# A change to a kernel

A Trainium2 kernel in raw Bass. Each change is traced through the code before it is run; then its result is given, and at the end why.

## The inputs

From the reference program:

~~~python
kernel_name = 'mk_seq_postln_d1_jaxref_r8_88af9b'
_drawn_inputs = setup_inputs
def setup_inputs(seed: int=0):
    np.random.seed(seed)
    _w = jnp.asarray
    def _L0_attn_setup():
        import jax, jax.numpy as jnp
        import numpy as np
        N_HEADS = 16
        MODEL_DIM = 128
        INPUT_DIM = 128
        HEAD_DIM = MODEL_DIM // N_HEADS
        key = jax.random.key(seed)
        k_x, k_wq, k_bq, k_wo, k_bo = jax.random.split(key, 5)
        B, S = (2, 256)
        x = jax.random.normal(k_x, (B, S, INPUT_DIM), dtype=jnp.float32)
        lim1 = 1.0 / np.sqrt(INPUT_DIM)
        w_qkv = jax.random.uniform(k_wq, (INPUT_DIM, 3 * MODEL_DIM), minval=-lim1, maxval=lim1, dtype=jnp.float32)
        b_qkv = jax.random.uniform(k_bq, (3 * MODEL_DIM,), minval=-lim1, maxval=lim1, dtype=jnp.float32)
        lim2 = 1.0 / np.sqrt(MODEL_DIM)
        w_out = jax.random.uniform(k_wo, (MODEL_DIM, MODEL_DIM), minval=-lim2, maxval=lim2, dtype=jnp.float32)
        b_out = jax.random.uniform(k_bo, (MODEL_DIM,), minval=-lim2, maxval=lim2, dtype=jnp.float32)
        return {'x': x, 'w_qkv': w_qkv, 'b_qkv': b_qkv, 'w_out': w_out, 'b_out': b_out}
    _L0_attn_in = _L0_attn_setup()
    def _L0_ffn_setup():
        import jax, jax.numpy as jnp
        import numpy as np
        D_MODEL, FF_DIM = (128, 256)
        N_SHARED, N_ROUTED, TOP_K = (1, 8, 2)
        BATCH, SEQ = (2, 256)
        key = jax.random.key(seed)
        ks = jax.random.split(key, 8)
        init = lambda k, shape: jax.random.normal(k, shape, jnp.float32) * 0.02
        x = jax.random.normal(ks[0], (BATCH, SEQ, D_MODEL), jnp.float32)
        Wg = init(ks[1], (D_MODEL, N_ROUTED))
        Ws1 = init(ks[2], (D_MODEL, FF_DIM))
        Ws3 = init(ks[3], (D_MODEL, FF_DIM))
        Ws2 = init(ks[4], (FF_DIM, D_MODEL))
        We1 = init(ks[5], (N_ROUTED, D_MODEL, FF_DIM))
        We3 = init(ks[6], (N_ROUTED, D_MODEL, FF_DIM))
        We2 = init(ks[7], (N_ROUTED, FF_DIM, D_MODEL))
        return {'x': x, 'Wg': Wg, 'Ws1': Ws1, 'Ws3': Ws3, 'Ws2': Ws2, 'We1': We1, 'We3': We3, 'We2': We2}
    _L0_ffn_in = _L0_ffn_setup()
    _d = {'L0_attn_x': _L0_attn_in['x'], 'L0_attn_w_qkv': _L0_attn_in['w_qkv'], 'L0_attn_b_qkv': _L0_attn_in['b_qkv'], 'L0_attn_w_out': _L0_attn_in['w_out'], 'L0_attn_b_out': _L0_attn_in['b_out'], 'L0_ffn_Wg': _L0_ffn_in['Wg'], 'L0_ffn_Ws1': _L0_ffn_in['Ws1'], 'L0_ffn_Ws3': _L0_ffn_in['Ws3'], 'L0_ffn_Ws2': _L0_ffn_in['Ws2'], 'L0_ffn_We1': _L0_ffn_in['We1'], 'L0_ffn_We3': _L0_ffn_in['We3'], 'L0_ffn_We2': _L0_ffn_in['We2']}
    _x0 = _d['L0_attn_x']
    _d['L0_attn_x'] = jax.random.normal(jax.random.fold_in(jax.random.key(seed), 1), (8, 512, 128), dtype=_x0.dtype)
    del _x0
    return _d
def setup_inputs(seed=0):
    import zlib
    import numpy as np
    out = dict(_drawn_inputs(seed))
    spreads = {}
    factors = {'L0_attn_w_qkv': 3.569,
     'L0_attn_b_qkv': 6.055,
     'L0_attn_w_out': 3.353,
     'L0_ffn_Wg': 8.0,
     'L0_ffn_Ws1': 8.0,
     'L0_ffn_Ws3': 8.0,
     'L0_ffn_Ws2': 8.0,
     'L0_ffn_We1': 8.0,
     'L0_ffn_We3': 8.0,
     'L0_ffn_We2': 8.0}
    for name, (base, spread) in spreads.items():
        noise = np.random.default_rng([zlib.crc32(name.encode()), seed]).standard_normal(out[name].shape)
        drawn = base * np.exp(spread * noise) if base else spread * noise
        out[name] = jnp.asarray(drawn.astype(out[name].dtype))
    for name, factor in factors.items():
        out[name] = (out[name] * factor).astype(out[name].dtype)
    return out
~~~

## The kernel

This version passes the check below. Parts that the changes do not touch are left out, as marked.

~~~python
from collections import namedtuple
from contextlib import ExitStack
import concourse.bass as bass
from concourse import mybir
F32 = mybir.dt.float32
F32R = mybir.dt.float32r
BF16 = mybir.dt.bfloat16
I32 = mybir.dt.int32
ALU = mybir.AluOpType
ACT = mybir.ActivationFunctionType
AX = mybir.AxisListType
P = 128
EPS = 1e-5
TOP_K = 2
class Jobs:
    def __init__(self, batches):
        self.quads = 4 * batches
        self.batches = batches
# ... lines 19 to 26 left out
        self.period = self.index["mT", 12] - self.index["mT", 8]
    def at(self, b, i, at):
        inner = not isinstance(b, int)
        s = 4 * b + i if not inner else 8
# ... lines 31 to 47 stand in the diff
        if at == 7 and i == 1 and (inner or 1 <= b <= self.batches):
            kinds.append("oT")
        return kinds
    def number(self, kind, b, i):
        if isinstance(b, int):
            return self.index[kind, 4 * b + i]
        return b * self.period + (self.index[kind, 8 + i] - 2 * self.period)
def layer(nc, x, w_qkv, b_qkv, w_out, b_out, wg, ws1, ws3, ws2, we1, we3, we2, out):
    B, S, D = x.shape
    E, _, F = we1.shape
    NC = 16
    HD = D // NC
    NCH = S // P
# ... lines 61 to 63 left out
    KR = 6 * HD
    KM = KR + 2
    HALF = P // 2
# ... lines 67 to 70 left out
    ROW = D + 2
# ... lines 72 to 74 left out
    jobs = Jobs(B)
# ... lines 76 to 79 left out
    with ctx:
        def sb(name, shape, dt=F32):
            return ctx.enter_context(nc.sbuf_tensor(name, shape, dt))
        def psum(name, shape):
            return ctx.enter_context(nc.psum_tensor(name, shape, F32))
        def sem(name):
            return ctx.enter_context(nc.semaphore(name))
# ... lines 87 to 105 left out
        ident = sb("ident", [P, P])
# ... lines 107 to 110 left out
        qkr = sb("qkr", [P, 2, 4, 32])
        parts = sb("parts", [P, 4, 6, 32], BF16)
# ... lines 113 to 119 stand in the diff
        pv_sb = sb("pv_sb", [P, 512])
        rden = sb("rden", [P, NCH, 4])
        vals = sb("vals", [P, NCH, 4, 4, HD])
        valsT = sb("valsT", [P, 512])
        xres = sb("xres", [P, NCH, D])
        res = sb("res", [P, NCH, D])
        stats = sb("stats", [P, NCH, 6])
# ... lines 127 to 132 stand in the diff
        rows = sb("rows", [P, NCH, TOP_K, ROW])
        ids_i = sb("ids_i", [P, NCH, TOP_K], I32)
# ... lines 135 to 137 left out
        tmp = sb("tmp", [P, NCH, E])
        hot = sb("hot", [P, TOP_K, NCH, E])
        both = sb("both", [P, NCH, E])
# ... lines 141 to 156 stand in the diff
        sel = sb("sel", [P, TOP_K, NCH, E])
        slot = sb("slot", [P, TOP_K, NCH])
        slot_i = sb("slot_i", [P, TOP_K, NCH], I32)
        all_ends = sb("all_ends", [P, B, E])
# ... lines 161 to 167 stand in the diff
        scoreB = psum("scoreB", [P, 2, 512])
        pvp = psum("pvp", [P, 512])
        shared = psum("shared", [P, 512])
# ... lines 171 to 176 left out
        cleared = sem("cleared")
        ones_set = sem("ones_set")
# ... lines 179 to 181 left out
        job_ready = sem("job_ready")
        job_read = sem("job_read")
# ... lines 184 to 186 left out
        stack_loaded = [sem("stack_loaded0"), sem("stack_loaded1")]
# ... lines 188 to 193 stand in the diff
        exp_done = sem("exp_done")
# ... lines 195 to 202 left out
        rstd_done = sem("rstd_done")
        x1_done = sem("x1_done")
        x1_stored = sem("x1_stored")
# ... lines 206 to 221 stand in the diff
            eng.wait_ge(s, value)
            if not isinstance(value, int) and eng.engine in ALONE:
                eng.sem_inc(passed, 1)
        def head_b(at):
            return at // 2 ^ 1
        def has(b, i, ahead):
            return not isinstance(b, int) or 0 <= 4 * b + i + ahead < QUADS
        def finishing(b):
            return not isinstance(b, int) or 1 <= b <= B
        def routing(b):
            return not isinstance(b, int) or 2 <= b <= B
# ... lines 233 to 240 left out
        def choose(dve, b, at):
            def done(n):
                dve.wait_ge(route_step, ROUTE_STEPS * b + n)
            def per_tile(ap):
                return ap[:, :, None].broadcast_to([P, NCH, E])
            experts = iota_e[:, None, :].broadcast_to([P, NCH, E])
            if at == 0:
# ... lines 248 to 255 stand in the diff
            elif at == 2:
                done(4)
                dve.scalar_tensor_tensor(tmp[:], tmp[:], float(E), experts, ALU.mult, ALU.add) \
                   .then_inc(route_step, 1)
                done(5)
                dve.tensor_reduce(pick[:], tmp[:], AX.X, ALU.min).then_inc(route_step, 1)
# ... lines 262 to 266 left out
            elif at == 4:
                done(8)
                dve.tensor_reduce(top[:, 1, :], g2[:], AX.X, ALU.max).then_inc(route_step, 1)
                done(9)
                dve.tensor_tensor(tmp[:], g2[:], per_tile(top[:, 1, :]), ALU.is_lt).then_inc(route_step, 1)
            elif at == 5:
                done(10)
                dve.scalar_tensor_tensor(tmp[:], tmp[:], float(E), experts, ALU.mult, ALU.add) \
# ... lines 275 to 373 stand in the diff
            for j in range(TOP_K):
                pool.tensor_copy(rows[:, :, j, 0:D], x1[:]).then_inc(rows_done, 1)
            need(pool, ids_done, b)
            pool.tensor_copy(rows[:, :, :, D].bitcast(I32), ids_i[:]).then_inc(rows_done, 1)
# ... lines 378 to 392 stand in the diff
            if kind == "xT":
                pe.wait_ge(x_loaded[i % 2], 16 * (2 * b + 2 + i // 2 + 1))
                ins = pe.transpose(shared[:, 0:P], xin[:, i % 2, :], ident[:])
            elif kind == "qkv":
# ... lines 397 to 399 left out
                if has(b, i, 4):
                    pe.matmul(shared[:, 0:P], wq[:], xT[:, i, :], start=True, stop=True)
                    ins = pe.matmul(shared[:, P:2 * P], wk[:], xT[:, i, :], start=True, stop=True)
                if has(b, i, 1):
                    for h in range(4):
                        for low in range(4):
                            ins = pe.matmul(shared[32 * low:32 * low + 32, 2 * P + 32 * h:2 * P + 32 * h + 32],
                                            xT[:, (i + 1) % 4, 32 * h:32 * h + 32],
# ... lines 408 to 415 stand in the diff
                    ins = pe.transpose(shared[:, c * P:(c + 1) * P], pv_sb[:, c * P:(c + 1) * P], ident[:])
            elif kind == "oT":
                for c in range(NCH):
                    ins = pe.transpose(shared[:, c * P:(c + 1) * P],
                                       vals[:, c].rearrange("p g h d -> p (g h d)"), ident[:])
            elif kind == "proj":
                pe.wait_ge(w_loaded, 16 * 7)
                for c in range(NCH):
                    ins = pe.matmul(shared[:, c * P:(c + 1) * P], valsT[:, c * P:(c + 1) * P], w_o[:],
                                    start=True, stop=True)
            elif kind == "x1T":
                pe.wait_ge(x1_done, b)
                for c in range(NCH):
                    ins = pe.transpose(shared[:, c * P:(c + 1) * P], x1[:, c, :], ident[:])
            elif kind == "counts":
                pe.wait_ge(route_step, ROUTE_STEPS * (b - 2) + CHOSEN)
                ins = count_rows(pe, shared)
            elif kind == "gate":
                for c in range(NCH):
                    ins = pe.matmul(shared[:, c * E:(c + 1) * E], x1T[:, c * P:(c + 1) * P], w_g[:],
                                    start=True, stop=True)
            ins.then_inc(job_ready, 1)
        def act_job(act, kind, b, i):
# ... lines 439 to 442 left out
            elif kind == "qkv":
                if has(b, i, 4):
# ... lines 445 to 447 left out
                    for k in range(2):
                        last = act.activation(qk32[:, k].rearrange("p h t -> p (h t)"), shared[:, k * P:(k + 1) * P],
                                              ACT.Identity, bias=bq[:, k:k + 1])
                if has(b, i, 1):
                    need(act, v_ready, q + 1)
# ... lines 453 to 458 stand in the diff
                act.activation(x1T[:], shared[:], ACT.Copy).then_inc(job_read, 1)
            elif kind == "gate":
                need(act, route_step, ROUTE_STEPS * (b - 2) + 1)
                act.activation(ge[:].rearrange("p t e -> p (t e)"), shared[:, 0:NCH * E], ACT.Exp,
                               scale=-1.0).then_inc(job_read, 1)
        def dve_job(dve, kind, b, i):
            q = 4 * b + i
            dve.wait_ge(job_ready, jobs.number(kind, b, i) + 1)
            if kind == "valsT":
                bank = shared[:].rearrange("p (q h c) -> p q h c", q=NCH, h=4)
                dve.wait_ge(job_read, jobs.number(kind, b, i))
                dve.reciprocal(rden[:], bank[:, :, :, HD]).then_inc(rden_done, 1)
                dve.wait_ge(rden_done, q - 1)
                if i == 2:
                    if not isinstance(b, int) or b >= 1:
                        dve.wait_ge(job_ready, jobs.number("oT", b, 1) + 1)
# ... lines 475 to 486 stand in the diff
                dve.tensor_tensor(res[:], shared[:].rearrange("p (q d) -> p q d", d=D), xres[:], ALU.add) \
                   .then_inc(job_read, 1)
# ... lines 489 to 518 stand in the diff
                sp.dma_start(x1_perm[b - 1, low], x1[32 * low:32 * low + 32]).then_inc(x1_stored, 16)
# ... lines 520 to 549 left out
        def attention_sync(sp):
# ... lines 551 to 580 left out
            def stage(b, i):
# ... lines 582 to 589 left out
                                 parts[:].rearrange("p h s t -> p (h s) t")).then_inc(parts_stored, 16)
# ... lines 591 to 597 stand in the diff
                    if has(b, i, -1):
                        need(sp, b_ready, 16 * q)
                    st = (i + 3) % 4
                    if isinstance(b, int) and n < 4:
                        sp.wait_ge(ones_set, n + 1)
# ... lines 603 to 625 left out
        def attention_gpsimd(pool):
# ... lines 627 to 636 left out
            def columns_of_blanks():
                pool.wait_ge(cleared, CLEARS)
                pool.memset(v[:, :, :, :, HD:HD + 1], 1.0).then_inc(blank_done, 1)
                pool.memset(blank[:, D:D + 1].bitcast(I32), 2 * TOP_K * TILES * P).then_inc(blank_done, 1)
            def clear_slots(n):
                pool.wait_ge(blank_done, 2)
                pool.dma_start(slots_dram[n * 8 * P:(n + 1) * 8 * P, :].rearrange("(p r) d -> p r d", p=P),
                               blank[:, None, :].broadcast_to([P, 8, ROW])).then_inc(scattered, 16)
# ... lines 645 to 655 stand in the diff
                    need(pool, parts_stored, 16 * n)
                    need(pool, split_done, n)
                    high, mid, low = parts[:, :, 0::5], parts[:, :, 1:5:3], parts[:, :, 2:4]
# ... lines 659 to 661 left out
                    pool.tensor_tensor(rest, full, high, ALU.subtract).then_inc(split_step, 1)
# ... lines 663 to 665 left out
                    pool.tensor_tensor(low, rest, mid, ALU.subtract).then_inc(split_done, 1)
                if isinstance(b, int) and q == -4:
                    columns_of_blanks()
                if has(b, i, 1):
                    need(pool, job_read, jobs.number("qkv", b, i) + 1)
                    need(pool, pv_done, q)
                    pool.wait_ge(w_loaded, 16 * 7)
                    pool.tensor_tensor(v[:, (i + 1) % 2, :, :, 0:HD], v_raw[:],
# ... lines 674 to 679 stand in the diff
                    need(pool, xr_loaded, 64 * b)
                    pool.tensor_tensor(xres[:], xres[:], b_o[:, None, :].broadcast_to([P, NCH, D]), ALU.add) \
                        .then_inc(xres_done, 1)
                if isinstance(b, int) and -1 <= q < SLOTS // 8 - 1:
# ... lines 684 to 686 left out
                if isinstance(b, int) and b == 1 and i == 3:
                    pool.wait_ge(scattered, CLEARED)
# ... lines 689 to 705 stand in the diff
            act.activation(wk[:].rearrange("p (d c) -> p c d", d=HD), w_raw[:, :, 1, :], ACT.Copy).then_inc(wk_done, 1)
            def stage(b, i):
                q = 4 * b + i
                if has(b, i, -2):
                    act.wait_ge(pv_done, q - 1)
                    if has(b, i, -3):
                        bb, ii = (b, i - 1) if i else (b - 1, 3)
                        act.wait_ge(job_ready, jobs.number("valsT", bb, ii) + 1)
                    act.activation(pv_sb[:], pvp[:], ACT.Copy).then_inc(pv_copied, 1)
                for j in range(4):
                    for u in range(2):
                        for c in range(2):
                            if has(b, i, 0):
                                act.wait_ge(b_ready, 16 * q + 4 * j + 2 * u + c + 1)
                                if j == 0 and u == 0 and c == 0:
                                    need(act, pv_done, q - 1)
# ... lines 722 to 728 stand in the diff
            act.wait_ge(pv_done, QUADS)
            act.wait_ge(job_ready, jobs.number("valsT", B, 0) + 1)
            act.activation(pv_sb[:], pvp[:], ACT.Copy).then_inc(pv_copied, 1)
        def attention_vector(dve):
# ... lines 733 to 738 left out
            def stage(b, i):
                q = 4 * b + i
# ... lines 741 to 781 stand in the diff
            pe.wait_ge(setup, 2)
            def stage(b, i):
# ... lines 784 to 786 left out
                def score_a(at, c):
                    if has(b, i, 2):
# ... lines 789 to 792 left out
                        ins = pe.matmul(scoreA[:, at % 2, c], qs[row:row + KR, st, j // 2, qc * P:(qc + 1) * P],
# ... lines 794 to 858 left out
        fmr = lb([4])
# ... lines 860 to 868 stand in the diff
        y2_rows = y2_dram[1:1 + TOP_K * TILES * P, :].rearrange("(b p c j) d -> b p (c j d)", p=P, c=NCH, j=TOP_K)
# ... lines 870 to 873 left out
        counts_read = sem("counts_read")
# ... lines 875 to 925 left out
        def moe_gpsimd(pool):
            pool.wait_ge(pv_done, QUADS)
            pool.iota(block_no_i[:], pattern=[[0, 1]], base=0, channel_multiplier=1).then_inc(late_const, 1)
            pool.memset(turn[:], 1.0).then_inc(late_const, 1)
# ... lines 930 to 938 stand in the diff
                need(pool, norm_done, 4 * n)
                pool.tensor_tensor(frs[:], fve[:], half[:], ALU.pow).then_inc(frs_done, 1)
                need(pool, frs_done, n + 1)
                pool.tensor_tensor(fmr[:], fneg[:], frs[:], ALU.mult).then_inc(fmr_done, 1)
# ... lines 943 to 956 left out
        def moe_sync(sp):
# ... lines 958 to 966 left out
            def block(g, r):
# ... lines 968 to 971 left out
                if exists(k, r):
                    at = NBUF * g.odd + r
                    sp.dma_start(eb[:, at, :], slots_dram[bass.ds(n * P, P), :]).then_inc(block_loaded[at], 16)
# ... lines 975 to 978 left out
                sp.wait_ge(out_stored[slot], 16 * (B // 2))
# ... lines 980 to 1013 stand in the diff
                                             ALU.mult).then_inc(owner_done, 1)
                    dve.wait_ge(owner_done, 1)
                    dve.tensor_reduce(owner[:], passed_ends[:].rearrange("p b e -> p (b e)"), AX.X, ALU.add) \
# ... lines 1017 to 1282 left out
~~~

## The check

Each version is built for the chip and then run in the instruction-level simulator with its race detector on. The run must end, and the outputs must be finite and agree with the reference within bounds. A version can fail by a data race, a semaphore race, a deadlock, NaN or inf, wrong values, a read of memory that it has not written, or a refusal by the build. The simulator fills memory that was never written with NaN and refuses most reads of bytes that still belong to an earlier tile. The race detector takes semaphore waits and drains, with what follows from them, as order. Queue order serves between TensorE's matmuls and transposes, except in the row-tile case below; on another engine it does not order a compute instruction's write after an earlier compute instruction's read, whatever the distance. It also counts as data races, when nothing orders them, two engines on one PSUM bank and 32-partition quadrant, reads included; two matmuls from different row tiles of one tiling mode into one bank and quadrant; and two Pool instructions in which different Q7 cores both read or both write the same 16 partitions, the cores being counted from each operand's start partition. A wait on an engine's compute instruction covers its earlier compute instructions. Most reads of SBUF or PSUM bytes last written under another tensor's name are refused, padding included.

## Change 1, to the kernel above

~~~diff
--- before.py
+++ after.py
@@ -31,17 +31,17 @@
         kinds = []
         if at == 0 and i == 2 and (inner or 1 <= b <= self.batches):
             kinds.append("proj")
-        if at == 5 and i == 3 and (inner or 1 <= b <= self.batches):
+        if at == 1 and i == 3 and (inner or 1 <= b <= self.batches):
             kinds.append("x1T")
-        if at == 1 and (inner or 0 <= s + 1 < self.quads):
+        if at == 2 and (inner or 0 <= s + 1 < self.quads):
             kinds.append("mT")
-        if at == 2 and i == 1 and (inner or 2 <= b <= self.batches):
+        if at == 7 and i == 0 and (inner or 2 <= b <= self.batches):
             kinds.append("counts")
         if at == 3 and (inner or 0 <= s - 2 < self.quads):
             kinds.append("valsT")
         if at == 4 and (inner or s + 4 < self.quads):
             kinds.append("xT")
-        if at == 7 and i == 3 and (inner or 1 <= b <= self.batches):
+        if at == 5 and i == 3 and (inner or 1 <= b <= self.batches):
             kinds.append("gate")
         if at == 6 and (inner or s + 4 < self.quads or 0 <= s + 1 < self.quads):
             kinds.append("qkv")
@@ -113,7 +113,9 @@
         qs = sb("qs", [P, 4, 2, 512], BF16)
         ks = sb("ks", [P, 4, 2, 512], BF16)
         mx = sb("mx", [P, 2, 4, NCH])
-        m2 = sb("m2", [16, 2, P], BF16)
+        mh = sb("mh", [P, 16], BF16)
+        ms = sb("ms", [P, 2, 16])
+        m2 = sb("m2", [32, P], BF16)
         v_raw = sb("v_raw", [P, 4, NCH, HD])
         v = sb("v", [P, 2, 4, NCH, 32])
         prob = sb("prob", [P, 2, 4, NCH, 512])
@@ -127,6 +129,7 @@
         mv = sb("mv", [P, NCH, 2])
         veps = sb("veps", [P, NCH])
         half = sb("half", [P, NCH])
+        minus = sb("minus", [P, NCH])
         rstd = sb("rstd", [P, NCH])
         x1 = sb("x1", [P, NCH, D])
         x1T = valsT
@@ -141,16 +144,14 @@
         top = sb("top", [P, TOP_K, NCH])
         pick = sb("pick", [P, NCH])
         tot = sb("tot", [P, NCH])
-        before = sb("before", [P, NCH, E])
-        count = sb("count", [P, E, NCH])
-        cum = sb("cum", [P, E, NCH])
+        places = sb("places", [P, (NCH + 1) * E])
         fits = sb("fits", [P, E, NCH])
-        held = sb("held", [P, E])
-        held2 = sb("held2", [P, E])
-        room = sb("room", [P, E])
+        held = sb("held", [P, NCH + 1, E])
+        base = sb("base", [P, E])
         shift = sb("shift", [P, E])
-        shift2 = sb("shift2", [P, E])
+        opened = sb("opened", [P, E])
         more = sb("more", [P, E])
+        first = sb("first", [P, E])
         ends = sb("ends", [P, E])
         end = sb("end", [P, 1])
         pos = sb("pos", [P, NCH, E])
@@ -161,7 +162,6 @@
         iota_i = sb("iota_i", [P, E], I32)
         iota_e = sb("iota_e", [P, E])
         limits = sb("limits", [P, NCH])
-        after_tile0 = sb("after_tile0", [P, E, NCH])
         ones = sb("ones", [P, P])
         lower = sb("lower", [P, P])
         scoreA = psum("scoreA", [P, 2, 2, 512])
@@ -188,6 +188,7 @@
         a_ready = sem("a_ready")
         max_done = sem("max_done")
         msplit_step = sem("msplit_step")
+        msplit_done = sem("msplit_done")
         m_loaded = sem("m_loaded")
         v_ready = sem("v_ready")
         b_ready = sem("b_ready")
@@ -206,16 +207,20 @@
         rows_done = sem("rows_done")
         const_done = sem("const_done")
         route_step = sem("route_step")
+        weigh_step = sem("weigh_step")
         ids_done = sem("ids_done")
         scattered = sem("scattered")
         CLEARED = 16 * (SLOTS // 8)
-        CONSTS = 11
+        CONSTS = 9
         high_done = sem("high_done")
         low_done = sem("low_done")
         SPLITS = [(QUADS - 2, at) for at in (1, 3, 5, 7)] + [(QUADS - 1, at) for at in (1, 3, 5, 6, 7)]
-        ROUTE_STEPS = 44
+        TOPS = 9
         CHOSEN = 14
-        PLACED = 38
+        ROUTE_STEPS = 31
+        CHOOSE_AT = {(3, 6): 0, (3, 7): 1, (0, 0): 2, (0, 1): 3, (0, 2): 4, (0, 4): 5, (0, 5): 6}
+        PLACE_AT = {(1, 0): 0, (1, 1): 1, (1, 2): 2, (1, 4): 3, (1, 5): 4, (1, 6): 5, (1, 7): 6, (2, 5): 7, (2, 6): 8,
+                    (2, 7): 9}
         def need(eng, s, value):
             if isinstance(value, int) and value <= 0:
                 return
@@ -248,8 +253,9 @@
                 dve.tensor_scalar(tmp[:], ge[:], 1.0, None, ALU.add).then_inc(route_step, 1)
                 done(1)
                 dve.reciprocal(g[:], tmp[:]).then_inc(route_step, 1)
+            elif at == 1:
                 done(2)
-            elif at == 1:
+                need(dve, weigh_step, 4 * b)
                 dve.tensor_reduce(top[:, 0, :], g[:], AX.X, ALU.max).then_inc(route_step, 1)
                 done(3)
                 dve.tensor_tensor(tmp[:], g[:], per_tile(top[:, 0, :]), ALU.is_lt).then_inc(route_step, 1)
@@ -275,99 +281,93 @@
                    .then_inc(route_step, 1)
                 done(11)
                 dve.tensor_reduce(pick[:], tmp[:], AX.X, ALU.min).then_inc(route_step, 1)
-            elif at == 6:
+            else:
                 done(12)
                 dve.tensor_tensor(hot[:, 1], experts, per_tile(pick[:]), ALU.is_equal).then_inc(route_step, 1)
                 done(13)
                 dve.tensor_tensor(both[:], hot[:, 0], hot[:, 1], ALU.add).then_inc(route_step, 1)
-            else:
-                dve.tensor_tensor(tot[:], top[:, 0, :], top[:, 1, :], ALU.add).then_inc(route_step, 1)
-                done(15)
-                dve.reciprocal(tot[:], tot[:]).then_inc(route_step, 1)
-                done(16)
-                need(dve, scattered, CLEARED + 16 * NCH * TOP_K * b)
-                dve.scalar_tensor_tensor(rows[:, :, :, D + 1].rearrange("p t j -> p j t"), top[:],
-                                         1.0 / (1 + TOP_K), tot[:, None, :].broadcast_to([P, TOP_K, NCH]),
-                                         ALU.mult, ALU.mult).then_inc(route_step, 1)
-        def read_counts(dve, b, bank, read):
-            dve.wait_ge(route_step, ROUTE_STEPS * b + 17)
-            dve.tensor_copy(before[:], bank[:, 0:NCH * E].rearrange("p (t e) -> p t e", e=E)) \
-               .then_inc(route_step, 1)
-            dve.wait_ge(route_step, ROUTE_STEPS * b + 18)
-            dve.tensor_copy(count[:], bank[:, NCH * E:2 * NCH * E].rearrange("p (t e) -> p e t", e=E)) \
-               .then_inc(read, 1)
+        def read_counts(dve, bank, read):
+            dve.tensor_copy(places[:], bank[:, 0:(NCH + 1) * E]).then_inc(read, 1)
         def read_counts_job(dve, b):
-            n = jobs.number("counts", b, 1)
+            n = jobs.number("counts", b, 0)
             dve.wait_ge(job_ready, n + 1)
-            read_counts(dve, b - 2, shared, job_read)
+            read_counts(dve, shared, job_read)
             dve.wait_ge(job_read, n + 1)
         def place(dve, b, at):
             def done(n):
                 dve.wait_ge(route_step, ROUTE_STEPS * b + n)
-            def per_expert(ap):
-                return ap[:, :, None].broadcast_to([P, E, NCH])
-            def by_tile(ap):
-                return ap[:, None, :].broadcast_to([P, NCH, E])
+            def by_tile(ap, tiles=NCH):
+                return ap[:, None, :].broadcast_to([P, tiles, E])
+            beyond = places[:, 0:NCH * E].rearrange("p (t e) -> p t e", e=E)
+            after = places[:, NCH * E:(NCH + 1) * E]
             if at == 0:
-                dve.tensor_tensor_scan(cum[:].rearrange("p e t -> p (e t)"),
-                                       after_tile0[:].rearrange("p e t -> p (e t)"),
-                                       count[:].rearrange("p e t -> p (e t)"), 0.0, ALU.mult, ALU.add) \
+                dve.tensor_tensor(pos[:], beyond, by_tile(base[:]), ALU.add).then_inc(route_step, 1)
+                dve.tensor_tensor(fits[:], after[:, :, None].broadcast_to([P, E, NCH]),
+                                  limits[:, None, :].broadcast_to([P, E, NCH]), ALU.is_gt).then_inc(route_step, 1)
+            elif at == 1:
+                done(16)
+                dve.tensor_reduce(more[:], fits[:], AX.X, ALU.add).then_inc(route_step, 1)
+            elif at == 2:
+                done(17)
+                dve.tensor_tensor_scan(ends[:], ones[:, 0:E], more[:], end[:, 0:1], ALU.mult, ALU.add) \
                    .then_inc(route_step, 1)
-                dve.tensor_tensor(fits[:], per_expert(room[:]), limits[:, None, :].broadcast_to([P, E, NCH]),
-                                  ALU.add).then_inc(route_step, 1)
-                done(19)
-                dve.tensor_tensor(held2[:], held[:], cum[:, :, NCH - 1], ALU.add).then_inc(route_step, 1)
-                done(21)
-                dve.tensor_tensor(fits[:], per_expert(held2[:]), fits[:], ALU.is_gt).then_inc(route_step, 1)
+                dve.scalar_tensor_tensor(held[:], by_tile(more[:], NCH + 1), -float(P), by_tile(after, NCH + 1),
+                                         ALU.mult, ALU.add).then_inc(route_step, 1)
+            elif at == 3:
+                done(18)
+                dve.tensor_tensor(first[:], ends[:], more[:], ALU.subtract).then_inc(route_step, 1)
+                dve.tensor_copy(end[:], ends[:, E - 1:E]).then_inc(route_step, 1)
+            elif at == 4:
+                done(20)
+                dve.scalar_tensor_tensor(shift[:], first[:], float(P), base[:], ALU.mult, ALU.subtract) \
+                   .then_inc(route_step, 1)
+                dve.tensor_copy(all_ends[:, bass.ds(b, 1), :], ends[:, None, :]).then_inc(route_step, 1)
+            elif at == 5:
                 done(22)
-                dve.tensor_reduce(more[:], fits[:], AX.X, ALU.add).then_inc(route_step, 1)
-                dve.tensor_tensor(cum[:], cum[:], count[:], ALU.subtract).then_inc(route_step, 1)
-            elif at == 1:
-                done(23)
-                dve.tensor_tensor_scan(ends[:], ones[:, 0:E], more[:], 0.0, ALU.mult, ALU.add) \
+                dve.scalar_tensor_tensor(tmp[:], beyond, 0.0, by_tile(shift[:]), ALU.is_ge, ALU.mult) \
                    .then_inc(route_step, 1)
+                dve.scalar_tensor_tensor(opened[:], more[:], 0.0, shift[:], ALU.is_gt, ALU.mult) \
+                   .then_inc(route_step, 1)
+            elif at == 6:
                 done(24)
-                dve.tensor_tensor(cum[:], cum[:], per_expert(held[:]), ALU.add).then_inc(route_step, 1)
-                done(25)
-                dve.tensor_scalar(ends[:], ends[:], end[:, 0:1], None, ALU.add).then_inc(route_step, 1)
+                dve.tensor_tensor(pos[:], pos[:], tmp[:], ALU.add).then_inc(route_step, 1)
+                dve.scalar_tensor_tensor(base[:], more[:], float(P), base[:], ALU.mult, ALU.add) \
+                   .then_inc(route_step, 1)
+            elif at == 7:
                 done(26)
-                dve.tensor_tensor(pos[:], before[:], cum[:].rearrange("p e t -> p t e"), ALU.add) \
-                   .then_inc(route_step, 1)
-            elif at == 2:
-                done(27)
-                dve.tensor_tensor(shift2[:], ends[:], more[:], ALU.subtract).then_inc(route_step, 1)
-                done(28)
-                dve.tensor_tensor(tmp[:], pos[:], by_tile(room[:]), ALU.is_ge).then_inc(route_step, 1)
-                done(29)
-                dve.scalar_tensor_tensor(shift2[:], shift2[:], float(P), room[:], ALU.mult, ALU.subtract) \
-                   .then_inc(route_step, 1)
-                done(30)
-                dve.tensor_tensor(pos[:], pos[:], by_tile(shift[:]), ALU.add).then_inc(route_step, 1)
-                done(31)
-                dve.tensor_tensor(shift2[:], shift2[:], shift[:], ALU.subtract).then_inc(route_step, 1)
-            elif at == 3:
-                done(33)
-                dve.tensor_tensor(tmp[:], tmp[:], by_tile(shift2[:]), ALU.mult).then_inc(route_step, 1)
-                done(34)
-                dve.tensor_tensor(pos[:], pos[:], tmp[:], ALU.add).then_inc(route_step, 1)
-                done(35)
                 dve.tensor_tensor(sel[:], hot[:], pos[:, None].broadcast_to([P, TOP_K, NCH, E]), ALU.mult) \
                    .then_inc(route_step, 1)
-                done(36)
+                done(27)
+                dve.tensor_tensor(base[:], base[:], opened[:], ALU.add).then_inc(route_step, 1)
+            elif at == 8:
+                done(28)
                 dve.tensor_reduce(slot[:], sel[:], AX.X, ALU.add).then_inc(route_step, 1)
-                done(37)
+            else:
+                done(30)
+                need(dve, scattered, CLEARED + 16 * NCH * TOP_K * b)
                 dve.tensor_copy(slot_i[:], slot[:]).then_inc(route_step, 1)
-            else:
-                dve.scalar_tensor_tensor(shift2[:], more[:], 0.0, shift2[:], ALU.is_gt, ALU.mult) \
-                   .then_inc(route_step, 1)
-                done(39)
-                dve.tensor_tensor(shift[:], shift[:], shift2[:], ALU.add).then_inc(route_step, 1)
-                dve.scalar_tensor_tensor(room[:], more[:], float(P), room[:], ALU.mult, ALU.add) \
-                   .then_inc(route_step, 1)
-                dve.tensor_copy(held[:], held2[:]).then_inc(route_step, 1)
-                dve.tensor_copy(end[:], ends[:, E - 1:E]).then_inc(route_step, 1)
-                dve.tensor_copy(all_ends[:, bass.ds(b, 1), :], ends[:, None, :]).then_inc(route_step, 1)
                 done(ROUTE_STEPS)
+        def split_maxima(pool, b, i):
+            n = 4 * b + i + 2
+            need(pool, max_done, 8 * (n + 1))
+            if has(b, i, 1):
+                need(pool, job_ready, jobs.number("mT", b, i) + 1)
+            maxima = mx[:, i % 2].rearrange("p h q -> p (h q)")
+            pool.tensor_copy(mh[:], maxima).then_inc(msplit_step, 1)
+            need(pool, msplit_step, n + 1)
+            pool.tensor_copy(ms[:, 0], mh[:]).then_inc(msplit_done, 1)
+            pool.tensor_tensor(ms[:, 1], maxima, mh[:], ALU.subtract).then_inc(msplit_done, 1)
+        def weigh_rows(pool, b):
+            need(pool, route_step, ROUTE_STEPS * b + TOPS)
+            pool.tensor_tensor(tot[:], top[:, 0, :], top[:, 1, :], ALU.add).then_inc(weigh_step, 1)
+            need(pool, weigh_step, 4 * b + 1)
+            pool.tensor_scalar(tot[:], tot[:], float(1 + TOP_K), None, ALU.mult).then_inc(weigh_step, 1)
+            need(pool, weigh_step, 4 * b + 2)
+            pool.tensor_tensor(tot[:], tot[:], minus[:], ALU.pow).then_inc(weigh_step, 1)
+            need(pool, weigh_step, 4 * b + 3)
+            pool.tensor_tensor(rows[:, :, :, D + 1].rearrange("p t j -> p j t"), top[:],
+                               tot[:, None, :].broadcast_to([P, TOP_K, NCH]), ALU.mult).then_inc(weigh_step, 1)
+            need(pool, weigh_step, 4 * b + 4)
         def copy_rows(pool, b):
             need(pool, x1_done, b + 1)
             need(pool, scattered, CLEARED + 16 * NCH * TOP_K * b)
@@ -378,15 +378,19 @@
             need(pool, rows_done, 3 * (b + 1))
             pool.tensor_scalar(ids_i[:], ids_i[:], NCH * P * TOP_K, None, ALU.add).then_inc(ids_done, 1)
         def scatter_rows(pool, b, copies):
-            need(pool, route_step, ROUTE_STEPS * b + PLACED)
+            need(pool, route_step, ROUTE_STEPS * (b + 1))
             for n in copies:
                 t, j = divmod(n, TOP_K)
                 pool.indirect_dma_start(slots_dram, bass.IndirectOffsetOnAxis(ap=slot_i[:, j, t:t + 1], axis=0),
                                         rows[:, t, j, :], None).then_inc(scattered, 16)
         def count_rows(pe, bank):
             both_flat = both[:].rearrange("p t e -> p (t e)")
-            pe.matmul(bank[:, 0:NCH * E], lower[:], both_flat, start=True, stop=True)
-            return pe.matmul(bank[:, NCH * E:2 * NCH * E], ones[:], both_flat, start=True, stop=True)
+            pe.matmul(bank[:, 0:(NCH + 1) * E], ident[:], held[:].rearrange("p t e -> p (t e)"), start=True, stop=False)
+            pe.matmul(bank[:, 0:NCH * E], lower[:], both_flat, start=False, stop=False)
+            for t in range(NCH, 0, -1):
+                ins = pe.matmul(bank[:, (NCH + 1 - t) * E:(NCH + 1) * E], ones[:], both_flat[:, 0:t * E],
+                                start=False, stop=(t == 1))
+            return ins
         def pe_job(pe, kind, b, i):
             q = 4 * b + i
             need(pe, job_read, jobs.number(kind, b, i))
@@ -408,8 +412,8 @@
                                             wv[:].rearrange("p (q l) d -> p l q d", l=4)[:, low],
                                             start=True, stop=True)
             elif kind == "mT":
-                pe.wait_ge(max_done, 8 * (q + 2))
-                ins = pe.transpose(shared[0:16, 0:P], mx[:, (i + 1) % 2].rearrange("p h q -> p (h q)"), ident[:])
+                pe.wait_ge(msplit_done, 2 * (q + 2))
+                ins = pe.transpose(shared[0:32, 0:P], ms[:].rearrange("p m x -> p (m x)"), ident[:])
             elif kind == "valsT":
                 pe.wait_ge(pv_copied, q - 1)
                 for c in range(NCH):
@@ -453,6 +457,9 @@
                     last = act.activation(v_raw[:].rearrange("p h c d -> p (h c d)"), shared[:, 2 * P:3 * P],
                                           ACT.Copy)
                 last.then_inc(job_read, 1)
+            elif kind == "mT":
+                need(act, m_loaded, 32 * (q + 1))
+                act.activation(m2[:], shared[0:32, 0:P], ACT.Copy).then_inc(job_read, 1)
             elif kind == "oT":
                 act.activation(valsT[:], shared[:], ACT.Copy).then_inc(job_read, 1)
             elif kind == "x1T":
@@ -475,12 +482,6 @@
                 dve.tensor_tensor(vals[:, :, (i - 2) % 4], bank[:, :, :, 0:HD],
                                   rden[:, :, :, None].broadcast_to([P, NCH, 4, HD]), ALU.mult) \
                     .then_inc(job_read, 1)
-            elif kind == "mT":
-                need(dve, m_loaded, 32 * (q + 1))
-                dve.tensor_scalar(m2[:, 0, :], shared[0:16, 0:P], -1.0, None, ALU.mult).then_inc(msplit_step, 1)
-                need(dve, msplit_step, q + 2)
-                dve.scalar_tensor_tensor(m2[:, 1, :], shared[0:16, 0:P], -1.0, m2[:, 0, :], ALU.mult,
-                                         ALU.subtract).then_inc(job_read, 1)
             elif kind == "proj":
                 dve.wait_ge(xres_done, b)
                 need(dve, x1_done, b - 1)
@@ -489,30 +490,26 @@
         def statistics(dve, b, at):
             if at == 1:
                 dve.wait_ge(job_read, jobs.number("proj", b, 2) + 1)
-            if at in (1, 3):
-                for c in range(at - 1, at + 1):
+            if at in (1, 2):
+                for c in range(2 * at - 2, 2 * at):
                     dve.bn_stats(stats[:, c, :], res[:, c, :]).then_inc(stats_done, 1)
-            if at == 5:
+            if at == 4:
                 dve.wait_ge(stats_done, NCH * b)
                 dve.sem_inc(passed, 1)
                 for c in range(NCH):
                     dve.bn_aggr(mv[:, c, :], stats[:, c, :]).then_inc(mv_done, 1)
-        def normalize(dve, b, at):
-            if at == 1:
-                dve.wait_ge(rstd_done, b)
-                need(dve, x1_stored, 64 * (b - 1))
-                need(dve, rows_done, 3 * (b - 1))
-            if at in (1, 3):
-                for c in range(at - 1, at + 1):
-                    ins = dve.tensor_scalar(x1[:, c, :], res[:, c, :], mv[:, c, 0:1], rstd[:, c:c + 1],
-                                            ALU.subtract, ALU.mult)
-                if at == 3:
-                    ins.then_inc(x1_done, 1)
-        def deviation(pool, b):
+        def normalize(pool, b):
             need(pool, mv_done, NCH * b)
             pool.tensor_scalar(veps[:], mv[:, :, 1], EPS, None, ALU.add).then_inc(veps_done, 1)
             need(pool, veps_done, b)
             pool.tensor_tensor(rstd[:], veps[:], half[:], ALU.pow).then_inc(rstd_done, 1)
+            need(pool, rstd_done, b)
+            need(pool, x1_stored, 64 * (b - 1))
+            need(pool, rows_done, 3 * (b - 1))
+            for c in range(NCH):
+                ins = pool.tensor_scalar(x1[:, c, :], res[:, c, :], mv[:, c, 0:1], rstd[:, c:c + 1],
+                                         ALU.subtract, ALU.mult)
+            ins.then_inc(x1_done, 1)
         def store_x1(sp, b):
             need(sp, x1_done, b)
             for low in range(4):
@@ -591,7 +588,7 @@
                 if has(b, i, 1):
                     sp.wait_ge(job_read, jobs.number("mT", b, i) + 1)
                     for m in range(2):
-                        sp.dma_start(qs[KR + m::HALF, (i + 1) % 4].rearrange("p h x -> p (h x)"), m2[:, m, :]) \
+                        sp.dma_start(qs[KR + m::HALF, (i + 1) % 4].rearrange("p h x -> p (h x)"), m2[16 * m:16 * m + 16]) \
                           .then_inc(m_loaded, 16)
                 if has(b, i, 3):
                     need(sp, parts_stored, 16 * (n + 1))
@@ -645,11 +642,13 @@
             def stage(b, i):
                 q = 4 * b + i
                 if finishing(b) and i == 2:
-                    deviation(pool, b)
+                    normalize(pool, b)
                 if scattering(b) and i == 3:
                     if has(b, i, 3):
                         need(pool, stack_loaded[(i + 3) % 2], 16 * STACK_DMAS * (2 * b + (i + 3) // 2 + 1))
                     scatter_rows(pool, b - 2, SCATTERED_AT[i, 0])
+                if has(b, i, 2):
+                    split_maxima(pool, b, i)
                 if has(b, i, 4):
                     n = q + 4
                     need(pool, job_read, jobs.number("qkv", b, i) + 1)
@@ -674,6 +673,7 @@
                                        bv[:, None].broadcast_to([P, 4, NCH, HD]), ALU.add).then_inc(v_ready, 1)
                 if routing(b) and i == 0:
                     copy_rows(pool, b - 2)
+                    weigh_rows(pool, b - 2)
                 if scattering(b) and i >= 2:
                     scatter_rows(pool, b - 2, SCATTERED_AT[i, 1])
                 if finishing(b) and i == 0:
@@ -689,17 +689,15 @@
             def routing_constants():
                 pool.iota(iota_i[:], pattern=[[1, E]], base=0, channel_multiplier=0).then_inc(const_done, 1)
                 pool.memset(ones[:], 1.0).then_inc(const_done, 1)
-                pool.memset(after_tile0[:], 1.0).then_inc(const_done, 1)
                 for low in range(4):
-                    pool.wait_ge(const_done, 3 + low)
+                    pool.wait_ge(const_done, 2 + low)
                     pool.iota(ids_i[32 * low:32 * low + 32], pattern=[[TOP_K * 4, NCH], [1, TOP_K]],
                               base=1 + TOP_K * low, channel_multiplier=TOP_K * NC).then_inc(const_done, 1)
-                pool.wait_ge(const_done, 7)
+                pool.wait_ge(const_done, 6)
                 pool.affine_select(out=lower[:], in_=ones[:], compare_op=ALU.is_gt, fill=0.0, base=0,
                                    pattern=[[1, P]], channel_multiplier=-1).then_inc(const_done, 1)
                 pool.tensor_copy(iota_e[:], iota_i[:]).then_inc(const_done, 1)
                 pool.tensor_scalar(limits[:], iota_i[:, 0:NCH], float(P), None, ALU.mult).then_inc(const_done, 1)
-                pool.memset(after_tile0[:, :, 0:1], 0.0).then_inc(const_done, 1)
             run_stages(pool, stage)
         def attention_scalar(act):
             act.wait_ge(qkv_loaded, 16)
@@ -722,7 +720,7 @@
                                 act.activation(prob[:, i % 2, head_b(2 * j), 2 * u + c, :], scoreB[:, c], ACT.Exp,
                                                scale=SCALE).then_inc(exp_done, 1)
                         for kind in jobs.at(b, i, 2 * j + u):
-                            if kind not in ("valsT", "proj", "mT", "counts"):
+                            if kind not in ("valsT", "proj", "counts"):
                                 act_job(act, kind, b, i)
             run_stages(act, stage)
             x_high(act, 0)
@@ -741,41 +739,41 @@
                 for at in range(8):
                     if has(b, i, 2):
                         dve.wait_ge(a_ready, 8 * (q + 2) + at + 1)
+                        if at == 0:
+                            need(dve, msplit_done, 2 * (q + 1))
                         h = at // 2
                         dve.tensor_reduce(mx[:, i % 2, h % 2 * 2 + h // 2, at % 2 * 2:at % 2 * 2 + 2], scoreA[:, at % 2], AX.X,
                                           ALU.max).then_inc(max_done, 1)
                     for kind in jobs.at(b, i, at):
-                        if kind in ("valsT", "proj", "mT"):
+                        if kind in ("valsT", "proj"):
                             dve_job(dve, kind, b, i)
                     if isinstance(b, int) and q == QUADS and at == 7:
                         x_low(dve, 0)
-                    if i == 0 and at % 2 and routing(b):
-                        if at == 1:
-                            dve.wait_ge(job_read, jobs.number("gate", b - 1, 3) + 1)
-                            dve.wait_ge(const_done, CONSTS)
-                        choose(dve, b - 2, at - 1)
-                        choose(dve, b - 2, at)
-                    if i == 1 and at == 2 and routing(b):
-                        read_counts_job(dve, b)
-                    if i == 1 and at >= 3 and at % 2 and routing(b):
-                        place(dve, b - 2, at // 2 - 1)
                     if i == 2 and finishing(b):
                         statistics(dve, b, at)
-                    if i == 2 and at >= 5 and at % 2 and routing(b):
-                        place(dve, b - 2, at // 2 + 1)
-                    if i == 3 and finishing(b):
-                        normalize(dve, b, at)
+                    if (i, at) in PLACE_AT and routing(b) and not (isinstance(b, int) and b == B):
+                        place(dve, b - 2, PLACE_AT[i, at])
+                    if i == 3 and at == 6 and finishing(b):
+                        dve.wait_ge(job_read, jobs.number("gate", b, 3) + 1)
+                        dve.wait_ge(const_done, CONSTS)
+                    if i == 3 and (i, at) in CHOOSE_AT and finishing(b):
+                        choose(dve, b - 1, CHOOSE_AT[i, at])
+                    if i == 0 and (i, at) in CHOOSE_AT and routing(b):
+                        choose(dve, b - 2, CHOOSE_AT[i, at])
+                    if i == 0 and at == 7 and routing(b):
+                        read_counts_job(dve, b)
                     if isinstance(b, int) and (q, at) in SPLITS:
                         split_weights(SPLITS.index((q, at)))
             dve.memset(v[:], 0.0).then_inc(cleared, 1)
-            dve.memset(ks[:, 0], 1.0).then_inc(ones_set, 1)
-            dve.memset(ks[:, 1], 1.0).then_inc(ones_set, 1)
+            dve.memset(ks[:, 0], -1.0).then_inc(ones_set, 1)
+            dve.memset(ks[:, 1], -1.0).then_inc(ones_set, 1)
             dve.memset(half[:], -0.5).then_inc(cleared, 1)
-            for state in (held, room, shift, end):
+            dve.memset(minus[:], -1.0).then_inc(cleared, 1)
+            for state in (held, base, end):
                 dve.memset(state[:], 0.0).then_inc(cleared, 1)
             dve.memset(blank[:], 0.0).then_inc(cleared, 1)
-            dve.memset(ks[:, 2], 1.0).then_inc(ones_set, 1)
-            dve.memset(ks[:, 3], 1.0).then_inc(ones_set, 1)
+            dve.memset(ks[:, 2], -1.0).then_inc(ones_set, 1)
+            dve.memset(ks[:, 3], -1.0).then_inc(ones_set, 1)
             dve.wait_ge(cleared, CLEARS)
             run_stages(dve, stage)
         def attention_tensor(pe):
@@ -860,9 +858,9 @@
         owner = lb([1])
         owner_i = lb([P], I32)
         late_owner = shared[0:1, 0:P]
-        BESIDE = {0: ("counts", "valsT"), 1: ("oT",), 2: ("proj",), 7: ("x1T",), 8: ("gate",)}
+        BESIDE = {0: ("valsT",), 1: ("oT",), 2: ("proj",), 7: ("x1T",), 8: ("gate",)}
         COUNT_AT, OWNER_AT = 16, 24
-        STAGE_OF = {"counts": 1, "valsT": 1, "oT": 1, "proj": 2, "x1T": 3, "gate": 3}
+        STAGE_OF = {"valsT": 1, "oT": 1, "proj": 2, "x1T": 3, "gate": 3}
         early = prob[:, 0].rearrange("p h c t -> p (h c t)")
         yb = early[:, TILES * D:TILES * D + 2 * 4 * TOP_K * D].rearrange("p (b c j d) -> p b c j d", b=2, c=4, j=TOP_K)
         z = early[:, TILES * D + 2 * 4 * TOP_K * D:][:, 0:2 * 4 * D].rearrange("p (b c d) -> p b c d", b=2, c=4)
@@ -930,9 +928,10 @@
             pool.wait_ge(late_const, 2)
             pool.tensor_copy(block_no[:], block_no_i[:]).then_inc(late_const, 1)
             pool.memset(turn[:, :, E - 1:E], float(1 - E)).then_inc(late_const, 1)
-            deviation(pool, B)
+            normalize(pool, B)
             scatter_rows(pool, B - 2, range(NCH * TOP_K))
             copy_rows(pool, B - 1)
+            weigh_rows(pool, B - 1)
             scatter_rows(pool, B - 1, range(NCH * TOP_K))
             def final_deviation(n):
                 need(pool, fve_done, 2 * (n + 1))
@@ -980,34 +979,32 @@
         def moe_vector(dve):
             def beside(n):
                 if n == 0:
-                    read_counts_job(dve, B)
                     dve_job(dve, "valsT", B, 1)
+                    place(dve, B - 2, 0)
                 elif n in (1, 2):
-                    place(dve, B - 2, n - 1)
+                    for at in range(5 * n - 4, 5 * n + 1 if n == 1 else 10):
+                        place(dve, B - 2, at)
                 elif n == 3:
                     dve_job(dve, "proj", B, 2)
                     statistics(dve, B, 1)
                 elif n == 4:
-                    statistics(dve, B, 3)
-                    statistics(dve, B, 5)
-                elif n == 5:
-                    place(dve, B - 2, 2)
-                elif n == 6:
-                    normalize(dve, B, 1)
-                    normalize(dve, B, 3)
-                elif n in (7, 8):
-                    place(dve, B - 2, n - 4)
+                    statistics(dve, B, 2)
+                    statistics(dve, B, 4)
                 elif n == 9:
                     dve.wait_ge(job_read, jobs.number("gate", B, 3) + 1)
                     choose(dve, B - 1, 0)
-                elif n in range(10, 17):
+                elif n in range(10, 16):
                     choose(dve, B - 1, n - 9)
                 elif n == 17:
                     dve.wait_ge(counts_ready, 1)
-                    read_counts(dve, B - 1, shared, counts_read)
+                    read_counts(dve, shared, counts_read)
                     dve.wait_ge(counts_read, 1)
-                elif n in range(18, 23):
-                    place(dve, B - 1, n - 18)
+                elif n in range(18, 22):
+                    for at in range(2 * n - 36, 2 * n - 34):
+                        place(dve, B - 1, at)
+                elif n == 22:
+                    place(dve, B - 1, 8)
+                    place(dve, B - 1, 9)
                 elif n == OWNER_AT - 1:
                     dve.wait_ge(late_const, 4)
                     dve.scalar_tensor_tensor(passed_ends[:], all_ends[:], block_no[:, 0:1], turn[:], ALU.is_le,
~~~

### Trace

1. Hunks in order.
- Job table: x1T to (i=3, at 1), mT to at 2, counts to (0,7), gate to (3,5).
- Buffers: `mh`, `ms`, `m2[32,P]`, `minus`, `places`, `held[P,5,E]`, `base`, `opened` and `first` appear; `before`, `count`, `cum`, `room`, `held2`, `shift2` and `after_tile0` go.
- Semaphores `msplit_done` and `weigh_step`; CONSTS 9, TOPS 9, ROUTE_STEPS 31.
- `choose` loses its weight steps, `place` is rewritten, the row weight moves to Pool.
- `split_maxima` is on Pool, `count_rows` accumulates in `shared`, the mT evacuation moves to ACT, normalization to Pool.
- SP reads `m2[16m:16m+16]`; the `ks` memsets become -1.
- The vector schedule and the late `beside` schedule are redistributed.

2. Step numbers of `choose`. at 0 gives 1, 2; at 1 gives 3, 4; at 2 gives 5, 6; the unseen at 3 must give 7, 8, since at 4 waits 8. at 4 gives 9, 10, so TOPS=9 covers `top[:,1]`. Then 11, 12 and 13, 14; CHOSEN=14 holds.

3. Step numbers of `place`: pos 15, fits 16, more 17, ends 18, held 19, first 20, end 21, shift 22, all_ends 23, tmp 24, opened 25, pos 26, base 27, sel 28, base 29, slot 30, slot_i 31. Waits: more at 16, ends at 17, first at 18, shift at 20, tmp at 22, pos at 24, sel at 26, second base at 27, slot at 28, slot_i at 30. Could the `end` copy overwrite what the scan still reads? The scan is step 18 and `done(18)` precedes the copy. `base` at 27 follows its reader, shift 22, through `done(24)`. The final `done(ROUTE_STEPS)` orders the next batch's writes to pos, fits, sel and tmp.

4. Counts matmuls. Identity times `held` opens columns 0:40 with start. `lower` adds to 0:32. t=4 adds tiles 0..3 to columns 8:40; t=3 adds tiles 0..2 to 16:40; t=2 to 24:40; t=1 to 32:40. Tile 2 receives tiles 1 and 0; slot 4 receives all four. The PSUM page of the Trainium skill says a start clears bits over the bank and the later matmuls accumulate where bits are set; the first write covers all 40 columns, so nothing stale is added. Four tensor matmuls share full row tiles, so queue order suffices.

5. Arithmetic. Initially held=0, base=0. With after=130, limits 0, 128, 256, 384 give more=2, held=-126, first=0, shift=0, base=256. Next batch: rank 0 has beyond=-126, pos=130, inside the open block. Rank 126 has beyond=0, and shift=first*128-256 sends it to the new block. If more=0, `opened` is 0 and base stays. after cannot exceed 512, so four limits suffice. The scan starts at `end`, replacing the separate addition. The values are right.

6. Maxima split. Stage q has n=q+2. Pool waits `max_done` 8(q+3), exactly the eight reductions of stage q. mh is read after `msplit_step` n+1. For n=1, Pool waits job_ready of mT at q=-1, which itself waited `msplit_done` 2; this frees both `ms` and `mh`. For n=0 there is no earlier user. DVE reusing `mx[:, i % 2]` at stage q waits `msplit_done` 2(q+1), covering quad q, the former user of that half. PE mT at q waits 2(q+2), splits 0..q+1. A middle trip q=10 gives n=12, max_done 104, mT waits 24, and DVE waits 22. Consistent.

7. mT output: [128,32] transposes to [32,128]; ACT waits m_loaded 32(q+1), so `m2` is free. Partitions 0..15 are high, 16..31 the remainder; each DMA carries 2048 elements, matching two partitions of 1024. The sign moved from `m2` to the -1 rows of `ks`, so the product is unchanged. The ACT exclusion list drops "mT" and DVE's list also drops it: one evacuator.

8. Could mT form a cycle? mT at q needs Pool's split in stage q-1; that needs DVE stage q-1 and PE's mT at q-1, both earlier. Pool work after the split (qkv, pv of stage q-1) is not needed for it. In (b,2) Pool first normalizes, needing mv_done from DVE at 4; no wait of that DVE path points to Pool's later work.

9. Normalize on Pool: rstd after veps, x1 after rstd_done. Overwriting rstd while the previous x1 instructions read it: DVE's proj waits `x1_done` b-1 before producing the stats that lead to mv_done b, closing this, and likewise `mv`, `stats`, `res`. PE's older x1T transposes precede the proj job_ready that DVE waited for. SP and row copies are covered by x1_stored and rows_done. The place of `store_x1` in SP's stages is left out.

10. Weights: Pool waits step 9, then chains 4b+1..4b+4. `top` is rewritten at (3,7) after `weigh_step` 4b; the matching weighing ran in the preceding stage (b,0). `rows` is free since `copy_rows` waited for `scattered`, and scatters follow the 4b+4 wait. top*(3*tot)^-1 equals the old weight. `minus` is memset on DVE: seven `cleared` increments remain seven among the printed ones.

11. Constants: iota 1, ones 2, four ids to 6, then 7, 8, 9. DVE now waits for 9 at (b=1, i=3, at 6), instead of a stage later. Pool's call site of `routing_constants` is left out. Were it after the split in stage 7, it would block, since that split needs DVE's at 7. The printed lines do not place it there; this stays a residual risk.

12. Count job. At (0,7) PE waits CHOSEN, reached by DVE at (0,5); DVE reads after its reduction at 7. `held` of the previous batch is step 19, earlier than that CHOSEN. Gate at (3,5) precedes DVE's wait at (3,6); ACT's gate needs only step 1 of the previous route.

13. Tail. Numbers run counts(B,0), valsT(B,1), oT, proj, x1T, gate, and BESIDE keeps that order. `place` B-2: 0 at n=0, 1..5 at n=1, 6..9 at n=2. `choose` B-1: 0 at 9, 1..6 at 10..15, before COUNT_AT 16. `place` B-1: 0..7 at 18..21, 8 and 9 at 22, before the owner step at 23. Pool normalizes B before waiting on B-2's slots, whose DVE steps come earlier. No cycle.

14. Legality: Pool touches only SBUF; new operands start at partition 0, so cores and quadrants agree. The small buffers do not grow in sum.

15. Weighing: no printed line fails. The riskiest new access is Pool's rewriting of `ms` and `mh` beside PE's transpose, closed by `need(pool, job_ready, jobs.number("mT", b, i) + 1)`. Unseen is the constants' call site, whose failure would be a deadlock. The forecast is a pass.

Verdict before the run: it passes the check (chance of passing: 80 in 100).

### Result

The version passed the check. It also gave the right result on a Trainium2 chip.

## Why change 1 passed

A near version failed with a data race:

~~~text
RaceCondition: Single-core race (core 0)
WRITE(slot_i) without proper synchronization with prior op READ(slot_i) that updates scattered to 800, but this WRITE only waited on scattered >= 784.
Prior Instruction I-1586 :  PL DMACopy out=[dt.float32@slots_dram_set:[[130, 9216], [1, 130]]] in=[dt.float32@rows_set:[[1040, 128], [1, 130]], dt.int32@slot_i_set:[[8, 128], [1, 1]], R[Pool_last_index_1584]] queue=qPoolDynamic mode=Copy oob_is_err=True cce_op=AluOpType.bypass single_packet=False ant_dge_precooked=False  update:S[scattered]+=16
[cut]
~~~

From that version to this one:

~~~diff
--- before.py
+++ after.py
@@ -345,4 +345,5 @@
             else:
                 done(30)
+                need(dve, scattered, CLEARED + 16 * NCH * TOP_K * b)
                 dve.tensor_copy(slot_i[:], slot[:]).then_inc(route_step, 1)
                 done(ROUTE_STEPS)
~~~

One place easily broken is the reuse of `slot_i`. Before the change, `choose` wrote the row weights on the Vector engine, so it held `need(dve, scattered, CLEARED + 16 * NCH * TOP_K * b)`. That wait also ordered the later `slot_i` copy after the previous batch's scatters. The change moves the weights to Pool in `weigh_rows`, so the Vector engine needs a wait of its own. `place` has it, directly before `dve.tensor_copy(slot_i[:], slot[:])`.

The near version differs by that line alone. Its message names a Pool indirect DMA reading `slot_i`, updating `scattered` to 800, against a write ordered only after 784. A batch adds 16 * 4 * 2 = 128. If CLEARED is 144 (the 9216 rows in the message suggest it; SLOTS is not printed), 784 is 144 + 5 * 128. The write is then likely batch 6's: `need(dve, weigh_step, 4 * b)` reaches `copy_rows` of batch 5, which waited for exactly 784. The restored wait would ask 912.

The rule, from the message and the DMA page, is that a DMA's full completion count, not a smaller one, shows it has finished. `done(30)` counts Vector steps and says nothing about scatters.

The trace in hindsight. The forecast was right, but no step examined the access the near version breaks. Step 3 numbers `slot_i` as 31 and checks only `route_step`; step 10 applies `scattered` to `rows` and not to the index buffer that the scatters also read. Step 15's choice, `ms` and `mh`, is a real reuse correctly closed, but not the one the near version shows failing. No step's conclusion is false, but step 4 ends on four matmuls where `count_rows` issues six (`ident`, `lower` and four with `ones`); all six use the full rows, so queue order covers them. Step 2 rested on the left-out `at == 3` branch, step 9 on the unseen call of `store_x1`, and step 11 on the unseen call of `routing_constants`; the pass settles these doubts for the simulator, and the chip's result was right too.

To carry over. When work is moved to another engine, list every later write on the old engine that its removed semaphore wait also protected, index buffers read by indirect DMAs included, and find each one's new wait.
